# A change to a kernel

A Trainium2 kernel in raw Bass. Each change is traced through the code before it is run; then its result is given, and at the end why.

## The inputs

From the reference program:

~~~python
kernel_name = 'mk_cond_seq_d1_seqx_r2_4bd396'
~~~

The reference program's inputs, by name, type and shape:

~~~text
x: float32 [8, 1024, 512]
cond_1024: float32 [8, 512]
L0_cond_Wqkv: float32 [512, 1536]
L0_cond_Wproj: float32 [512, 512]
L0_cond_bproj: float32 [512]
L0_cond_W1: float32 [512, 2048]
L0_cond_b1: float32 [2048]
L0_cond_W2: float32 [2048, 512]
L0_cond_b2: float32 [512]
L0_cond_g1: float32 [512]
L0_cond_be1: float32 [512]
L0_cond_g2: float32 [512]
L0_cond_be2: float32 [512]
L0_cond_Wada: float32 [512, 3072]
L0_cond_bada: float32 [3072]
~~~

## The kernel

This version passes the check below. Parts that the changes do not touch are left out, as marked.

~~~python
from contextlib import ExitStack
import concourse.bass as bass
from concourse import mybir
ALU = mybir.AluOpType
ACT = mybir.ActivationFunctionType
AX_X = mybir.AxisListType.X
F32 = mybir.dt.float32
F32R = mybir.dt.float32r
P = 128
EPS = 1e-5
MASKED = -1e30
LOWEST = -3e38
GH = 4
HALF = 512
QUART = 256
NCH = 20
SLOTS = NCH // 2
BODY_STEPS = 2 * NCH
BODY_SLOTS = 2 * SLOTS
ERING = 8
SRING = 2
XB = 512
NXR = XB // P
AHEAD = 3
A_TURNS = 4
A_NV, A_NQK = 4, 8
# ... lines 27 to 31 left out
HIGH = (1, 0)
LOW = (0, 1)
QK_RING = 4
V_RING = 4
# ... lines 36 to 49 left out
RA = 256
OUT_LAG = 3
ATT_AT, ATT_SPLIT_AT, BASE_AT = 0, 1, 4
INVERT_AT = {5: 0, 9: 1, 14: 2, 15: 3}
PROJECT_AT = (5, 6)
RESIDUAL_AT = (6, 7)
# ... lines 56 to 64 stand in the diff
        for kt in range(2 * quarter + 2):
            q0 = max(QUART * quarter, P * kt)
            out.append((quarter, kt, q0, QUART * (quarter + 1) - q0))
    return out
MAXES = (
# ... lines 70 to 79 left out
NMX = len(MAXES)
# ... lines 81 to 83 left out
CHUNKS = score_chunks()
DIAG = [c for c, (_, kt, q0, _) in enumerate(CHUNKS) if q0 == P * kt]
DIAG_SLOTS = [i for i in range(SLOTS) if 2 * i in DIAG]
OTHER_SLOTS = [i for i in range(SLOTS) if i not in DIAG_SLOTS]
LAST_SLOT = {CHUNKS[2 * i][0]: i for i in DIAG_SLOTS}
# ... lines 89 to 104 left out
def wait(eng, sem, value):
    if isinstance(value, int) and value <= 0:
        return
    eng.wait_ge(sem, value)
def build(nc, x, cond, Wqkv, Wproj, bproj, W1, b1, W2, b2, g1, be1, g2, be2, Wada, bada, out):
    B, T, D = x.shape
    H, HD = 16, 32
    F = W1.shape[1]
    KT = D // P
    FT = F // P
    ROWS = B * T
    QK3 = 3 * D
    SCALE = float(HD) ** -0.5
    IPB = H // GH
    NIT = B * IPB
    NU = NIT // 2
    NXB = ROWS // XB
    NA = ROWS // RA
    NR = RA // P
    KTN = T // P
    assert NIT == NA == 32 and NXB == NU == 16 and KT == 4 and NR == 2 and T == 1024 and IPB == 4
    x_rows = x.rearrange("b t d -> (b t) d")
    out_rows = out.rearrange("b t d -> (b t) d")
    qk_dram = nc.dram_tensor("qk_split", (2, IPB, P, 2, ROWS), F32, kind="Internal").ap()
    v_dram = nc.dram_tensor("values", (ROWS, D), F32, kind="Internal").ap()
    o_dram = nc.dram_tensor("attended", (D, ROWS), F32, kind="Internal").ap()
    s_dram = nc.dram_tensor("sums", (H, ROWS), F32, kind="Internal").ap()
    mod_dram = nc.dram_tensor("modulation", (6, B, D), F32, kind="Internal").ap()
    with ExitStack() as keep:
        sems = {}
        def sem(name):
            if name not in sems:
                sems[name] = keep.enter_context(nc.semaphore(name))
            return sems[name]
        def sb(stack, name, shape, dt=F32):
            return stack.enter_context(nc.sbuf_tensor(name, shape, dt))
        def sb_full_low(stack, name, shape):
            with nc.sbuf_tensor(name + "_full", shape, F32) as full:
                pass
            return full, sb(stack, name + "_l", shape, F32R)
        def psum(stack, name, shape):
            return stack.enter_context(nc.psum_tensor(name, shape, F32))
        ident = sb(keep, "ident", [P, P])
        coef = sb(keep, "coef", [P, 4, B, KT])
        b1c = sb(keep, "b1c", [P, FT])
        gb = sb(keep, "gb", [P, 4, KT])
        power = sb(keep, "power", [P, NXR])
        att = ExitStack()
        wqkv_h = sb(att, "wqkv_h", [P, KT, QK3], F32R)
        wqkv, wqkv_l = sb_full_low(att, "wqkv", [P, KT, QK3])
        xin = sb(att, "xin", [P, NXR, D])
# ... lines 156 to 167 stand in the diff
        e = sb(att, "e", [P, ERING, GH, QUART])
        qst = sb(att, "qst", [P, 2, GH, HALF], F32R)
        es = sb(att, "es", [P, SRING, GH, QUART])
        xn_first = es[:].rearrange("p s h q -> p (s h q)").rearrange("p (r d) -> p r d", r=NXR)
        with ExitStack() as setup:
# ... lines 173 to 184 stand in the diff
        psS = psum(att, "psS", [P, GH, HALF])
        psT = psum(att, "psT", [P, 2, HALF])
        psA = psum(att, "psA", [P, 2, HALF])
        psO = psA[:, 0, :]
        att.close()
        mlp = ExitStack()
        NP1 = (F + D) * KT // 1024
        wa_h = sb(mlp, "w1p_h", [P, NP1, 1024], F32R)
        wa, wa_l = sb_full_low(mlp, "w1p", [P, NP1, 1024])
        w1_h, w1_l = (t[:, 0:KT * F // 1024].rearrange("p a b -> p (a b)").rearrange("p (k f) -> p k f", k=KT)
# ... lines 195 to 221 stand in the diff
        m_loaded = [sem(f"m_loaded{s}") for s in range(2)]
        max_loaded = [sem(f"max_loaded{s}") for s in range(2)]
        v_loaded = [sem(f"v_loaded{s}") for s in range(2)]
        qk_stored = [sem(f"qk_stored{s}") for s in range(QK_RING)]
        v_stored = [sem(f"v_stored{s}") for s in range(V_RING)]
        o_stored = [sem(f"o_stored{s}") for s in range(2)]
        A_NLO = A_NQK
        w1_v = W1.rearrange("(k p) (h f) -> p k h f", p=P, h=2)
        w2_v = W2.rearrange("(k p) d -> p k d", p=P)
        wp_v = Wproj.rearrange("(k p) d -> p k d", p=P)
# ... lines 232 to 239 stand in the diff
            i = u * 2 + ahead
            return i // IPB, i % IPB
# ... lines 242 to 262 left out
        def _(sp):
# ... lines 264 to 267 left out
                sp.dma_start(gb[:, n], v).then_inc(sem("small_loaded"), 16)
            sp.dma_start(b1c[:], b1).then_inc(sem("small_loaded"), 16)
# ... lines 270 to 288 left out
                  .then_inc(sem("mod_stored"), 16)
# ... lines 290 to 298 left out
                sp.wait_ge(sem("o_copied"), i * 4 + n + 1)
# ... lines 300 to 314 left out
                wait(sp, sem("scores_ready"),
                     u * (2 * BODY_STEPS) + (ahead - 1) * (2 * NCH) + (4 * (LAST_SLOT[p] + 1) if p else 0))
# ... lines 317 to 320 left out
                wait(sp, sem("scores_ready"), u * (2 * BODY_STEPS) + (ahead - 1) * (2 * NCH) + 4 * (LAST_SLOT[p] + 1))
# ... lines 322 to 324 left out
            def load_max(u, ahead):
# ... lines 326 to 329 left out
                wait(sp, sem("max_formed"), u * (2 * NMX) + (ahead - 1) * NMX)
                past(sp, "sp")
                for tile, kind in ((kmx, K), (qmx, Q)):
                    src = qk_dram[kind, hg, :, HIGH[kind]] if isinstance(u, int) else \
# ... lines 334 to 336 left out
            def load_v(u, ahead):
# ... lines 338 to 343 left out
                src = v_dram[bass.ds(b * T, T)].rearrange("(k p) c -> p k c", p=P)
# ... lines 345 to 348 left out
            for ia in range(2):
                for n in range(A_NV, A_ITEMS):
# ... lines 351 to 354 left out
                    if ia == 1 and n == A_NV + IPB:
                        store_modulation(2, 6)
                        sp.wait_ge(sem("mod_stored"), 32)
# ... lines 358 to 364 left out
                load_q(0, 0, p)
            load_max(0, 1)
# ... lines 367 to 372 stand in the diff
                if isinstance(u, int) and u == NU - 1:
                    src = wp_v[:, 2 * q:2 * q + 2]
                    dst = wa[:, n].rearrange("p (k d) -> p k d", k=2)
                else:
                    src = w1_v[:, bass.ds((u - PIECE_BODY) * 2 + q // 2, 1), q % 2].rearrange("p k f -> p (k f)")
                    dst = wa[:, bass.ds(n, 1)].rearrange("p a f -> p (a f)")
                sp.dma_start(dst, src).then_inc(sem(f"w1p_loaded{q}"), 16)
            def body(u, with_a, with_ln, after_a, pieces):
                last = isinstance(u, int) and u == NU - 1
                for s in range(BODY_STEPS):
# ... lines 383 to 400 left out
                    if item and item[1] >= A_NV:
                        a_store(*item)
                    if with_ln and s in LOAD_X_AT:
# ... lines 404 to 409 stand in the diff
            body(NU - AHEAD - 1, True, False, True, 0)
            body(NU - AHEAD, False, False, True, 4)
            body(NU - 2, False, False, False, 4)
            body(NU - 1, False, False, False, 2)
            o_store(NU - 1, 1, 2)
# ... lines 415 to 461 stand in the diff
            with sp.Fori(1, NA // 2 - 1) as uu:
                for par in range(2):
                    during(uu * 2 + par, par, True, True)
# ... lines 465 to 467 left out
            for par in range(2):
                sp.wait_ge(sem(f"out_stored{par}"), 16 * (NA // 2))
        @block.tensor
        def _(pe):
            pe.wait_ge(sem("ident_ready"), 1)
            pe.wait_ge(sem("silu_ready"), 1)
            for k in range(KT):
                mm = pe.transpose(psA[:, 0, k * B:(k + 1) * B], csb[:, 3, k * P:(k + 1) * P], ident[0:B, 0:B])
            mm.then_inc(sem("cond_turned"), 1)
            pe.wait_ge(sem("cond_copied"), 1)
            def modulation(first, end):
                for n in range(first, end + 1):
                    if n < end:
                        pe.wait_ge(sem(f"wada_loaded{n}"), 16)
                        wait(pe, sem("mod_ready"), n - 1)
                        for k in range(KT):
                            mm = pe.matmul(psT[0:B, n % 2, :], sT[:, k, :], wada[:, n, k, :],
                                           start=(k == 0), stop=(k == KT - 1))
                        mm.then_inc(sem("mod_formed"), 1)
                    if n > first:
                        pe.wait_ge(sem("mod_ready"), n)
                        for k in range(KT):
                            c = ((n - 1) * KT + k) * B
                            mm = pe.transpose(psS[:, int(n > 2), c:c + B], mod[:, n - 1, k * P:(k + 1) * P], ident[0:B, 0:B])
# ... lines 492 to 543 left out
                    wait(pe, sem("m_turned"), i)
# ... lines 545 to 551 left out
                mm.then_inc(sem("max_formed"), 1)
# ... lines 553 to 566 left out
                wait(pe, sem("exp_done"), u * (2 * BODY_STEPS) + (first - 1 if with_a or first < 3 else first - 2))
# ... lines 568 to 572 left out
                mm.then_inc(sem("scores_ready"), 1)
            def added_sums(u, t):
                h, i = divmod(t, SLOTS)
                pe.wait_ge(sem("added"), (u * 2 + h) * SLOTS + i + 1)
                past(pe, "pe")
                for hd in range(GH):
                    mm = pe.matmul(psO[HD * hd:HD * (hd + 1), QUART:2 * QUART], ones[:],
# ... lines 580 to 582 left out
            def values(u, t):
# ... lines 584 to 589 left out
                if CHUNKS[2 * i][1] == 0:
                    wait(pe, sem("o_copied"), it * 4 + 3 - CHUNKS[2 * i][0])
                if i in DIAG_SLOTS:
                    pe.wait_ge(sem("masked"), it * len(DIAG) + 2 * DIAG_SLOTS.index(i) + 2)
                else:
                    pe.wait_ge(sem("exp_done"), (u * BODY_STEPS + 2 * t + 2) * 2)
                past(pe, "pe")
                for d in range(2):
                    quarter, kt, q0, w = CHUNKS[2 * i + d]
                    c = q0 - QUART * quarter
                    for hd in range(GH):
                        mm = pe.matmul(psO[HD * hd:HD * (hd + 1), c:c + w], vst[:, h, kt, HD * hd:HD * (hd + 1)],
                                       e[:, (2 * t + d) % ERING, hd, 0:w], start=(kt == 0), stop=True,
                                       skip_group_check=True)
                if i in DIAG_SLOTS:
                    for hd in range(GH):
                        mm = pe.matmul(psO[HD * hd:HD * (hd + 1), QUART:QUART + P], ones[:],
                                       e[:, 2 * t % ERING, hd, 0:P], start=False, stop=True, skip_group_check=True)
                    pe.wait_ge(sem("added"), it * SLOTS + i + 1)
                    past(pe, "pe")
                    for hd in range(GH):
# ... lines 611 to 616 stand in the diff
                    h, r = divmod(s, NCH)
                    ahead = u == 0 and s == 0
# ... lines 619 to 638 left out
                        values(u, t - 1)
                    if late:
# ... lines 641 to 646 stand in the diff
                if ia == 0:
                    pe.wait_ge(sem("wqkv_lo"), KT // 2)
# ... lines 649 to 664 left out
            for u in range(1, NU - AHEAD - 1):
                body(u, True, True)
            body(NU - AHEAD - 1, True, False)
# ... lines 668 to 699 stand in the diff
            def mlp_out(u, m):
                if isinstance(u, int) and u == 0 and m % 2 == 0:
                    pe.wait_ge(sem("w2_lo"), m // 2 + 1)
                pe.wait_ge(sem("h_lo"), u * FT + m + 1)
                for r in range(NR):
# ... lines 705 to 711 stand in the diff
            def rows(u, par, prepare):
                for m in range(FT):
                    hidden(u, par, m)
                    if prepare:
                        if m in PROJECT_AT:
                            project(u + 1, 1 - par, PROJECT_AT.index(m))
                        if m == TURN2_AT:
                            turn2(u + 1)
                    if m >= OUT_LAG:
# ... lines 721 to 730 stand in the diff
                for par in range(2):
                    rows(uu * 2 + par, par, True)
            rows(NA - 2, 0, True)
# ... lines 734 to 737 left out
        def _(act):
            act.wait_ge(sem("cond_loaded"), 16)
            act.activation(csb[:, 1], csb[:, 0], ACT.Exp, scale=-1.0).then_inc(sem("cond_exp"), 1)
# ... lines 741 to 743 left out
            def a_modulate(ia, k, alone):
                b = ia // 2
                act.wait_ge(sem("a_turned"), ia * A_TURNS + k + 1)
                ca, cb = (coef[:, w, b, k:k + 1] if isinstance(ia, int) else
# ... lines 748 to 750 left out
            def a_copy(ia, n, alone):
                if n < A_NV:
                    wait(act, v_stored[n % V_RING], (ia * (A_NV // V_RING) + n // V_RING) * 16)
                    dst, src = vout[:, n % V_RING], psA[:, item_bank(n, alone), :]
                else:
                    m = n - A_NV
                    wait(act, qk_stored[m % QK_RING], (ia * (A_NQK // QK_RING) + m // QK_RING) * 16)
                    dst, src = qk_hl[:, m % QK_RING, LOW[m // IPB]], psA[:, item_bank(n, alone), :]
                act.wait_ge(sem("a_formed"), ia * A_ITEMS + n + 1)
                act.activation(dst, src, ACT.Copy).then_inc(sem("a_copied"), 1)
            def exps(u, s, with_a):
# ... lines 762 to 765 left out
                for hp in range(2):
                    act.wait_ge(sem("scores_ready"), (u * BODY_STEPS + s) * 2 + hp + 1)
                    act.activation(e[:, s % ERING, 2 * hp:2 * hp + 2, 0:w], score_bank(s, hp, with_a)[:, :, 0:w],
                                   ACT.Exp, scale=SCALE).then_inc(sem("exp_done"), 1)
            def o_copy(u, it, n):
                i = u * 2 + it
                wait(act, o_stored[n % 2], i * 64 + n // 2 * 32)
                act.wait_ge(sem("pv_done"), i * SLOTS + LAST_SLOT[3 - n] + 1)
                act.activation(o_sb[:, n % 2, :], psO, ACT.Copy).then_inc(sem("o_copied"), 1)
# ... lines 775 to 779 left out
            def v_store(ia, n):
                act.wait_ge(sem("a_copied"), ia * A_ITEMS + n + 1)
                past(act, "act")
                act.dma_start(v_dram[bass.ds(ia * XB + n * P, P)], vout[:, n]).then_inc(v_stored[n], 16)
            def place_max(u, ahead, half):
                wait(act, sem("scores_ready"),
                     u * (2 * BODY_STEPS) + (ahead - 1) * (2 * NCH) + 4 * (LAST_SLOT[2 * half] + 1))
                act.wait_ge(sem("m_turned"), u * 2 + ahead + 1)
# ... lines 788 to 793 stand in the diff
                    h, r = divmod(s, NCH)
                    exps(u, s, with_a)
# ... lines 796 to 804 left out
                        a_copy(u + AHEAD, item_ended(s), False)
                    if with_ln and s in TURN_AT:
# ... lines 807 to 812 stand in the diff
            act.wait_ge(sem("coef_ready"), 1)
            for k in range(A_TURNS):
# ... lines 815 to 826 left out
            body(NU - AHEAD - 1, True, False, True, 0)
            body(NU - AHEAD, False, False, True, 4)
# ... lines 829 to 852 stand in the diff
                act.activation(h_full[:, m % 4, :], psH[:, m % 4, 0:RA], ACT.Gelu, bias=b1c[:, m:m + 1])\
# ... lines 854 to 864 stand in the diff
                for par in range(2):
                    rows(uu * 2 + par, par, True)
            rows(NA - 2, 0, True)
            rows(NA - 1, 1, False)
        @block.vector
        def _(dve):
            dve.memset(mx[:], LOWEST).then_inc(sem("mx_set"), 1)
            dve.memset(kst[96:97].bitcast(F32), -1.0).then_inc(sem("kst_set"), 1)
# ... lines 873 to 877 left out
            dve.tensor_tensor(csb[:, 3], csb[:, 0], csb[:, 2], ALU.mult).then_inc(sem("silu_ready"), 1)
            def wqkv_low(k):
                dve.wait_ge(sem("wqkv_hi"), k + 1)
                dve.tensor_tensor(wqkv_l[:, k, :], wqkv[:, k, :], wqkv_h[:, k, :].bitcast(F32),
                                  ALU.subtract).then_inc(sem("wqkv_lo"), 1)
# ... lines 883 to 947 left out
                dve.wait_ge(sem("max_formed"), i * NMX + n + 1)
# ... lines 949 to 966 left out
                dve.tensor_copy(m_row[:], psS[0:GH * KTN, 0, 0:P]).then_inc(sem("m_turned"), 1)
# ... lines 968 to 996 left out
            dve.wait_ge(sem("small_loaded"), 5 * 16)
# ... lines 998 to 1035 left out
            def invert(u, k):
                dve.wait_ge(sem("o_loaded"), 5 * 16 * (u + 1))
                dve.reciprocal(oin[:, 1, k], oin[:, 1, k]).then_inc(sem("sums_inverted"), 1)
# ... lines 1039 to 1051 stand in the diff
                dve.tensor_tensor(bias1[:, 0], bias1[:, 0], gate1[:], ALU.mult).then_inc(sem("bias1_ready"), 1)
                dve.wait_ge(sem("bias1_ready"), u + 1)
                dve.wait_ge(sem("xc_loaded"), 16 * (u + 1))
                dve.tensor_tensor(xc[:], xc[:], bias1[:].to_broadcast([P, NR, D]), ALU.add)\
                   .then_inc(sem("xc_based"), 1)
            def residual(u, par, r):
                dve.wait_ge(sem("projected"), u * NR + r + 1)
                wait(dve, sem("y_added"), 2 * (u - 1) + r - 1)
                dve.tensor_tensor(tmp[:, r], psP[:, r], gate1[:], ALU.mult).then_inc(sem("gated"), 1)
                dve.wait_ge(sem("gated"), u * NR + r + 1)
# ... lines 1062 to 1072 stand in the diff
                    past(dve, "dve")
                    dve.bn_aggr(aggr2[:, r], stats2[:, r]).then_inc(sem("ln2_aggr"), 1)
                dve.wait_ge(sem("ln2_aggr"), u * NR + NR)
                dve.tensor_scalar_add(veps2[:], aggr2[:, :, 1], EPS).then_inc(sem("ln2_veps"), 1)
# ... lines 1077 to 1098 stand in the diff
                dve.tensor_copy(h_h[:, m % 4, :], h_full[:, m % 4, :]).then_inc(sem("h_hi"), 1)
            def finish(u, par):
# ... lines 1101 to 1112 stand in the diff
                if m == ATT_SPLIT_AT:
                    attended_split(u, par)
                if m == BASE_AT:
# ... lines 1116 to 1130 left out
            def rows(u, par, prepare, inverts):
# ... lines 1132 to 1137 left out
                    if inverts and m in INVERT_AT:
                        invert(u + 2, INVERT_AT[m])
            for k in range(KT):
# ... lines 1141 to 1149 stand in the diff
                for par in range(2):
                    rows(uu * 2 + par, par, True, True)
            rows(NA - 2, 0, True, False)
# ... lines 1153 to 1155 left out
        def _(pool):
            pool.memset(ident[:], 0.0).then_inc(sem("pool_set"), 1)
            pool.memset(mask_q[:], 0.0).then_inc(sem("pool_set"), 1)
            pool.memset(power[:], -0.5).then_inc(sem("pool_set"), 1)
# ... lines 1160 to 1177 left out
            def mask(u, s):
                if s % NCH in DIAG:
                    pool.wait_ge(sem("exp_done"), (u * BODY_STEPS + s) * 2 + 2)
                    past(pool, "pool")
                    at = e[:, s % ERING, :, 0:P]
                    pool.affine_select(out=at, in_=at, compare_op=ALU.is_ge, fill=0.0, base=0,
                                       pattern=[[0, GH], [1, P]], channel_multiplier=-1).then_inc(sem("masked"), 1)
            def add(u, t):
                h, i = divmod(t, SLOTS)
                first, second, to = e[:, 2 * t % ERING], e[:, (2 * t + 1) % ERING], es[:, i % SRING]
                if i in DIAG_SLOTS:
                    pool.wait_ge(sem("masked"), (u * 2 + h) * len(DIAG) + 2 * DIAG_SLOTS.index(i) + 2)
                    first, second, to = first[:, :, P:QUART], second[:, :, 0:P], to[:, :, 0:P]
                else:
                    pool.wait_ge(sem("exp_done"), (u * BODY_STEPS + 2 * t + 2) * 2)
                last = (i - SRING) % SLOTS
                if last in DIAG_SLOTS:
                    wait(pool, sem("pv_done"), u * BODY_SLOTS + t - SRING + 1)
                else:
                    wait(pool, sem("summed"), (u * 2 + h) * len(OTHER_SLOTS) + OTHER_SLOTS.index(last) + 1)
                past(pool, "pool")
                pool.tensor_tensor(to, first, second, ALU.add).then_inc(sem("added"), 1)
            def piece_low(u, q, part):
                n = (u - PIECE_BODY) * 4 + q
                cols = slice(part * 512, (part + 1) * 512)
# ... lines 1203 to 1208 stand in the diff
                    if s % 2 == 1:
                        add(u, s // 2)
                    item = ended(u, s - 1, with_a, after_a)
                    if item:
# ... lines 1213 to 1218 stand in the diff
                            piece_low(u, q, part)
            a_rstd(0)
            for k in (1, 3):
# ... lines 1222 to 1232 left out
                body(u, True, True, True, 0)
            body(NU - AHEAD - 1, True, False, True, 0)
# ... lines 1235 to 1262 stand in the diff
            rows(NA - 1, False)
_INS = ['x', 'cond_1024', 'L0_cond_Wqkv', 'L0_cond_Wproj', 'L0_cond_bproj', 'L0_cond_W1', 'L0_cond_b1',
# ... lines 1265 to 1288 left out
~~~

## The check

Each version is built for the chip and then run in the instruction-level simulator with its race detector on. The run must end, and the outputs must be finite and agree with the reference within bounds. A version can fail by a data race, a semaphore race, a deadlock, NaN or inf, wrong values, a read of memory that it has not written, or a refusal by the build. The simulator fills memory that was never written with NaN and refuses most reads of bytes that still belong to an earlier tile.

## Change 1, to the kernel above

~~~diff
--- before.py
+++ after.py
@@ -56,9 +56,13 @@
 STATS_AT, RSTD_AT, NORM_AT, TURN2_AT, REST_AT = 8, 9, 10, 11, 11
 ROWS_HI_AT, ROWS_LO_AT = 12, 13
 FINISH_AT = OUT_LAG - 1
+FIRST_LOAD_AT, FIRST_RELOAD_AT = 14, 30
+FIRST_PROJECT_AT, FIRST_TURN2_AT, FIRST_RSTD_AT, FIRST_MODULATE_AT = (25, 26), 35, 33, 37
+W2_SHIFT, W2_EARLY, W2_EARLY_AT = 4, 2, 36
 PIECE_BODY = 13
 PIECE_AT = {7: 0, 15: 1, 23: 2, 31: 3}
 PIECE_LOW_LAG = 2
+SMALL = 128 + 32 + 24 + 8 + 4 + 4 + 32 + 64 + 32 + 128
 def score_chunks():
     out = []
     for quarter in reversed(range(4)):
@@ -156,12 +160,6 @@
         xm_h = sb(att, "xm_h", [P, KT, XB], F32R)
         xm_l = sb(att, "xm_l", [P, KT, XB], F32R)
         qk_hl = sb(att, "qk_hl", [P, QK_RING, 2, XB])
-        mask_q = sb(att, "mask_q", [P, 1, 1, P])
-        sT = sb(att, "sT", [P, KT, B])
-        stats = sb(att, "stats", [P, NXR, 6])
-        aggr = sb(att, "aggr", [P, NXR, 2])
-        rstd = sb(att, "rstd", [P, NXR])
-        veps = sb(att, "veps", [P, NXR])
         vout = sb(att, "vout", [P, V_RING, D])
         with nc.sbuf_tensor("wada", [P, 6, KT, D], F32) as wada:
             pass
@@ -173,12 +171,18 @@
             bada_sb = sb(setup, "bada_sb", [B, 6, D])
             mod = sb(setup, "mod", [B, 6, D])
             csb = sb(setup, "csb", [B, 4, D])
-        kst = sb(att, "kst", [P, GH, T + QUART], F32R)
+        vst = sb(att, "vst", [P, 2, KTN, GH * HD])
         qmx = sb(att, "qmx", [P, 2, T], F32R)
         kmx = sb(att, "kmx", [P, 2, T], F32R)
-        vst = sb(att, "vst", [P, 2, KTN, GH * HD])
+        kst = sb(att, "kst", [P, GH, T + QUART], F32R)
+        o_sb = sb(att, "o_sb", [P, 2, HALF])
+        mask_q = sb(att, "mask_q", [P, 1, 1, P])
+        sT = sb(att, "sT", [P, KT, B])
+        stats = sb(att, "stats", [P, NXR, 6])
+        aggr = sb(att, "aggr", [P, NXR, 2])
+        rstd = sb(att, "rstd", [P, NXR])
+        veps = sb(att, "veps", [P, NXR])
         ones = sb(att, "ones", [P, HD])
-        o_sb = sb(att, "o_sb", [P, 2, HALF])
         mx = sb(att, "mx", [P, 2, GH, KTN])
         mxc = sb(att, "mxc", [P, 2, GH, KTN // 2])
         m_row = sb(att, "m_row", [GH * KTN, P], F32R)
@@ -195,27 +199,33 @@
                       for t in (wa_h, wa_l))
         wp_h, wp_l = (t[:, KT * F // 1024:NP1].rearrange("p a b -> p (a b)").rearrange("p (k d) -> p k d", k=KT)
                       for t in (wa_h, wa_l))
+        xc = sb(mlp, "xc", [P, NR, D])
+        gate1 = sb(mlp, "gate1", [P, D])
+        bias1 = sb(mlp, "bias1", [P, 1, D])
+        bias2 = sb(mlp, "bias2", [P, 1, D])
+        gate2_0 = sb(mlp, "gate2_0", [P, D])
+        tmp = sb(mlp, "tmp", [P, 2, D])
         w2_h = sb(mlp, "w2_h", [P, FT, D], F32R)
         w2_full, w2_l = sb_full_low(mlp, "w2", [P, FT, D])
+        x1_0 = sb(mlp, "x1_0", [P, NR, D])
         oin = sb(mlp, "oin", [P, 2, KT, RA])
-        a_h = sb(mlp, "a_h", [P, 2, KT, RA], F32R)
-        a_full, a_l = sb_full_low(mlp, "a", [P, 2, KT, RA])
-        xc = sb(mlp, "xc", [P, NR, D])
-        x1 = sb(mlp, "x1", [P, 2, NR, D])
-        gate1 = sb(mlp, "gate1", [P, D])
-        gate2 = sb(mlp, "gate2", [P, 2, D])
-        bias1 = sb(mlp, "bias1", [P, 1, D])
-        bias2 = sb(mlp, "bias2", [P, 1, D])
-        tmp = sb(mlp, "tmp", [P, 2, D])
+        a_h0 = sb(mlp, "a_h0", [P, KT, RA], F32R)
+        a_h1 = sb(mlp, "a_h1", [P, KT, RA], F32R)
+        a_full1, a_l1 = sb_full_low(mlp, "a1", [P, KT, RA])
+        x1_1 = sb(mlp, "x1_1", [P, NR, D])
         h_h = sb(mlp, "h_h", [P, 4, RA], F32R)
         h_full, h_l = sb_full_low(mlp, "h", [P, 4, RA])
+        gate2_1 = sb(mlp, "gate2_1", [P, 2, D])[:, 0]
+        sb(mlp, "beside", [P, SMALL])
+        a_full0, a_l0 = sb_full_low(mlp, "a0", [P, KT, RA])
+        a_h, a_full, a_l, x1, gate2 = (a_h0, a_h1), (a_full0, a_full1), (a_l0, a_l1), (x1_0, x1_1), (gate2_0, gate2_1)
         stats2 = sb(mlp, "stats2", [P, NR, 6])
         aggr2 = sb(mlp, "aggr2", [P, NR, 2])
         rstd2 = sb(mlp, "rstd2", [P, NR])
         veps2 = sb(mlp, "veps2", [P, NR])
+        psP = psum(mlp, "psP", [P, 2, D])
         psY = psum(mlp, "psY", [P, NR, D])
         psH = psum(mlp, "psH", [P, 4, D])
-        psP = psum(mlp, "psP", [P, 2, D])
         mlp.close()
         q_loaded = [sem(f"q_loaded{p}") for p in range(4)]
         k_loaded = [sem(f"k_loaded{p}") for p in range(4)]
@@ -232,8 +242,10 @@
         wq_v = Wqkv.rearrange("(k p) n -> p k n", p=P)
         wa_v = Wada.rearrange("(k p) n -> p k n", p=P)
         W2_PIECES = FT // 2
+        def w2_at(m):
+            return (m + W2_SHIFT) % FT
         def w2_piece(t, n):
-            return t[:, 2 * n:2 * n + 2, :]
+            return t[:, w2_at(2 * n):w2_at(2 * n) + 2, :]
         def past(eng, name):
             eng.sem_inc(sem(f"past_{name}"), 1)
         def group(u, ahead):
@@ -367,6 +379,54 @@
             load_v(0, 0)
             for n in range(A_NV, A_ITEMS):
                 a_store(AHEAD - 1, n)
+            def load_attended(u):
+                rows = bass.ds(u * RA, RA)
+                wait(sp, sem("att_ready"), u)
+                sp.dma_start(oin[:, 0], o_dram.rearrange("(k p) r -> p k r", p=P)[:, :, rows])\
+                  .then_inc(sem("o_loaded"), 16)
+                s_v = s_dram.rearrange("(k j) r -> j k r", j=GH)
+                for j in range(GH):
+                    sp.dma_start(oin[HD * j:HD * (j + 1), 1], s_v[j, :, rows].partition_broadcast(HD))\
+                      .then_inc(sem("o_loaded"), 16)
+            def load_gate(dst, m, u, done):
+                b = u // IPB
+                src = mod_dram[m, b] if isinstance(u, int) else \
+                    mod_dram[m, bass.ds(b, 1)].rearrange("a d -> (a d)")
+                sp.dma_start(dst, src.partition_broadcast(P)).then_inc(done, 16)
+            def load_x_gate(u):
+                wait(sp, sem("x1_based"), u)
+                load_gate(gate1[:], 2, u, sem("gate1_loaded"))
+                for dst, src in ((bias1[:, 0], bproj), (bias2[:, 0], b2)):
+                    sp.dma_start(dst, src.partition_broadcast(P)).then_inc(sem("gate1_loaded"), 16)
+                wait(sp, sem("turned2"), 2 * u)
+                sp.dma_start(xc[:], x_rows[bass.ds(u * RA, RA)].rearrange("(r p) d -> p r d", p=P))\
+                  .then_inc(sem("xc_loaded"), 16)
+            def load_gate2(u, par):
+                wait(sp, sem("y_added"), 2 * (u - 1) if not isinstance(u, int) or u > 0 else 0)
+                load_gate(gate2[par][:], 5, u, sem("gate2_loaded"))
+            def store_rows(u, par):
+                sp.wait_ge(sem("y_added"), 2 * u + 2)
+                sp.dma_start(out_rows[bass.ds(u * RA, RA)].rearrange("(r p) d -> p r d", p=P), x1[par][:])\
+                  .then_inc(sem(f"out_stored{par}"), 16)
+            def during(u, par, stores, loads):
+                if stores:
+                    store_rows(u - 1, 1 - par)
+                load_gate2(u + 1, 1 - par)
+                if loads:
+                    load_attended(u + 2)
+                    load_x_gate(u + 2)
+            def load_first():
+                for n in range(2):
+                    sp.wait_ge(o_stored[n], 64 * IPB)
+                sp.wait_ge(sem("max_formed"), NIT * NMX)
+                load_attended(0)
+                for n in range(QK_RING):
+                    sp.wait_ge(qk_stored[n], NXB * A_NQK // QK_RING * 16)
+                for n in range(V_RING):
+                    sp.wait_ge(v_stored[n], NXB * A_NV // V_RING * 16)
+                sp.wait_ge(sem("mod_stored"), 32)
+                load_x_gate(0)
+                load_gate2(0, 0)
             def load_piece(u, q):
                 n = (u - PIECE_BODY) * 4 + q
                 sp.wait_ge(sem("a_formed"), NXB * A_ITEMS)
@@ -404,6 +464,10 @@
                         load_x(u + AHEAD + 1, LOAD_X_AT.index(s))
                     if s in (1, 2, 3, 4) and s - 1 < pieces:
                         load_piece(u, s - 1)
+                    if last and s == FIRST_LOAD_AT:
+                        load_first()
+                    if last and s == FIRST_RELOAD_AT:
+                        load_attended(1)
             body(0, True, True, False, 0)
             with sp.Fori(1, NU - AHEAD - 1) as u:
                 body(u, True, True, True, 0)
@@ -415,47 +479,6 @@
             o_store(NU - 1, 1, 3)
             for n in range(2):
                 sp.wait_ge(o_stored[n], 64 * NIT)
-            def load_attended(u):
-                rows = bass.ds(u * RA, RA)
-                wait(sp, sem("att_ready"), u)
-                sp.dma_start(oin[:, 0], o_dram.rearrange("(k p) r -> p k r", p=P)[:, :, rows])\
-                  .then_inc(sem("o_loaded"), 16)
-                s_v = s_dram.rearrange("(k j) r -> j k r", j=GH)
-                for j in range(GH):
-                    sp.dma_start(oin[HD * j:HD * (j + 1), 1], s_v[j, :, rows].partition_broadcast(HD))\
-                      .then_inc(sem("o_loaded"), 16)
-            def load_gate(dst, m, u, done):
-                b = u // IPB
-                src = mod_dram[m, b] if isinstance(u, int) else \
-                    mod_dram[m, bass.ds(b, 1)].rearrange("a d -> (a d)")
-                sp.dma_start(dst, src.partition_broadcast(P)).then_inc(done, 16)
-            def load_x_gate(u):
-                wait(sp, sem("x1_based"), u)
-                load_gate(gate1[:], 2, u, sem("gate1_loaded"))
-                for dst, src in ((bias1[:, 0], bproj), (bias2[:, 0], b2)):
-                    sp.dma_start(dst, src.partition_broadcast(P)).then_inc(sem("gate1_loaded"), 16)
-                wait(sp, sem("turned2"), 2 * u)
-                sp.dma_start(xc[:], x_rows[bass.ds(u * RA, RA)].rearrange("(r p) d -> p r d", p=P))\
-                  .then_inc(sem("xc_loaded"), 16)
-            def load_gate2(u, par):
-                wait(sp, sem("y_added"), 2 * (u - 1) if not isinstance(u, int) or u > 0 else 0)
-                load_gate(gate2[:, par], 5, u, sem("gate2_loaded"))
-            def store_rows(u, par):
-                sp.wait_ge(sem("y_added"), 2 * u + 2)
-                sp.dma_start(out_rows[bass.ds(u * RA, RA)].rearrange("(r p) d -> p r d", p=P), x1[:, par])\
-                  .then_inc(sem(f"out_stored{par}"), 16)
-            def during(u, par, stores, loads):
-                if stores:
-                    store_rows(u - 1, 1 - par)
-                load_gate2(u + 1, 1 - par)
-                if loads:
-                    load_attended(u + 2)
-                    load_x_gate(u + 2)
-            load_attended(0)
-            sp.wait_ge(sem("mod_stored"), 32)
-            load_x_gate(0)
-            load_gate2(0, 0)
-            load_attended(1)
             load_x_gate(1)
             during(0, 0, False, True)
             during(1, 1, True, True)
@@ -611,6 +634,27 @@
                         mm = pe.matmul(psO[HD * hd:HD * (hd + 1), QUART + P:2 * QUART], ones[:],
                                        es[:, i % SRING, hd, 0:P], start=False, stop=True, skip_group_check=True)
                 mm.then_inc(sem("pv_done"), 1)
+            def project(u, par, r):
+                if isinstance(u, int) and u == 0 and r == 0:
+                    pe.wait_ge(sem("w1p_lo"), 2 * NP1)
+                    pe.wait_ge(sem("m_turned"), NIT)
+                pe.wait_ge(sem("att_lo"), u + 1)
+                wait(pe, sem("y2_done"), 2 * (u - 1) + r + 1 if not isinstance(u, int) or u > 0 else 0)
+                n = 0
+                for k in range(KT):
+                    for a, w in ((a_h, wp_h), (a_h, wp_l), (a_l, wp_h)):
+                        mm = pe.matmul(psP[:, r, :], a[par][:, k, r * P:(r + 1) * P], w[:, k, :],
+                                       start=(n == 0), stop=(n == 3 * KT - 1))
+                        n += 1
+                mm.then_inc(sem("projected"), 1)
+            def turn2(u):
+                pe.wait_ge(sem("xn2_ready"), u + 1)
+                for n in range(2):
+                    for k in range(2):
+                        for r in range(NR):
+                            mm = pe.transpose(psP[:, n, k * RA + r * P:k * RA + (r + 1) * P],
+                                              xc[:, r, (2 * n + k) * P:(2 * n + k + 1) * P], ident[:])
+                    mm.then_inc(sem("turned2"), 1)
             def body(u, with_a, with_ln):
                 last = isinstance(u, int) and u == NU - 1
                 for s in range(BODY_STEPS):
@@ -641,6 +685,10 @@
                         a_item(u + AHEAD, *at, False, with_ln)
                     if with_ln and s == TURN_AT[-1]:
                         a_turn(u + AHEAD + 1, A_TURNS - 1, False)
+                    if last and s in FIRST_PROJECT_AT:
+                        project(0, 0, FIRST_PROJECT_AT.index(s))
+                    if last and s == FIRST_TURN2_AT:
+                        turn2(0)
             for k in range(A_TURNS):
                 a_turn(0, k, True)
             for ia in range(AHEAD):
@@ -668,32 +716,18 @@
             for u in range(NU - AHEAD, NU):
                 body(u, False, False)
             values(NU - 1, BODY_SLOTS - 1)
-            def project(u, par, r):
-                pe.wait_ge(sem("att_lo"), u + 1)
-                wait(pe, sem("y2_done"), 2 * (u - 1) + r + 1 if not isinstance(u, int) or u > 0 else 0)
-                n = 0
-                for k in range(KT):
-                    for a, w in ((a_h, wp_h), (a_h, wp_l), (a_l, wp_h)):
-                        mm = pe.matmul(psP[:, r, :], a[:, par, k, r * P:(r + 1) * P], w[:, k, :],
-                                       start=(n == 0), stop=(n == 3 * KT - 1))
-                        n += 1
-                mm.then_inc(sem("projected"), 1)
-            def turn2(u):
-                pe.wait_ge(sem("xn2_ready"), u + 1)
-                for n in range(2):
-                    for k in range(2):
-                        for r in range(NR):
-                            mm = pe.transpose(psP[:, n, k * RA + r * P:k * RA + (r + 1) * P],
-                                              xc[:, r, (2 * n + k) * P:(2 * n + k + 1) * P], ident[:])
-                    mm.then_inc(sem("turned2"), 1)
             def hidden(u, par, m):
                 if m == 0:
                     pe.wait_ge(sem("rows_lo"), u + 1)
+                if isinstance(u, int) and u == 0 and m == 0:
+                    pe.wait_ge(sem("exp_done"), NU * BODY_STEPS * 2)
+                if isinstance(u, int) and u == 0 and m == 2:
+                    pe.wait_ge(sem("o_copied"), 4 * NIT)
                 wait(pe, sem("gelu_done"), u * FT + m - 3)
                 n = 0
                 for k in range(KT):
                     for w, a in ((w1_h, a_h), (w1_h, a_l), (w1_l, a_h)):
-                        mm = pe.matmul(psH[:, m % 4, 0:RA], w[:, k, m * P:(m + 1) * P], a[:, par, k, :],
+                        mm = pe.matmul(psH[:, m % 4, 0:RA], w[:, k, m * P:(m + 1) * P], a[par][:, k, :],
                                        start=(n == 0), stop=(n == 3 * KT - 1))
                         n += 1
                 mm.then_inc(sem("hidden_ready"), 1)
@@ -705,7 +739,7 @@
                     if m == 0:
                         wait(pe, sem("gated2"), 2 * u - 1 + r if not isinstance(u, int) or u > 0 else 0)
                     for n, (a, w) in enumerate(((h_h, w2_h), (h_h, w2_l), (h_l, w2_h))):
-                        mm = pe.matmul(psY[:, r, :], a[:, m % 4, r * P:(r + 1) * P], w[:, m, :],
+                        mm = pe.matmul(psY[:, r, :], a[:, m % 4, r * P:(r + 1) * P], w[:, w2_at(m), :],
                                        start=(m == 0 and n == 0), stop=(m == FT - 1 and n == 2),
                                        skip_group_check=True)
                 mm.then_inc(sem("mlp_done"), 1)
@@ -721,10 +755,6 @@
                         mlp_out(u, m - OUT_LAG)
                     elif not (isinstance(u, int) and u == 0):
                         mlp_out(u - 1, FT + m - OUT_LAG)
-            pe.wait_ge(sem("w1p_lo"), 2 * NP1)
-            for r in range(NR):
-                project(0, 0, r)
-            turn2(0)
             for par in range(2):
                 rows(par, par, True)
             with pe.Fori(1, NA // 2 - 1) as uu:
@@ -788,6 +818,22 @@
                 past(act, "act")
                 act.dma_start(qst[96:97, half].rearrange("a j q -> a (j q)").bitcast(F32),
                               m_row[16 * half:16 * half + 16, :].bitcast(F32)).then_inc(m_loaded[half], 16)
+            def modulate2(u, par):
+                b = u // IPB
+                for n in range(2):
+                    act.wait_ge(sem("turned2"), 2 * u + n + 1)
+                    for k in range(2):
+                        kk = 2 * n + k
+                        ca, cb = (coef[:, w, b, kk:kk + 1] if isinstance(u, int) else
+                                  coef[:, w, bass.ds(b, 1), kk] for w in (2, 3))
+                        a = act.activation(a_full[par][:, kk, :], psP[:, n, k * RA:(k + 1) * RA],
+                                           ACT.Identity, scale=ca, bias=cb)
+                    a.then_inc(sem("y2_done"), 1)
+            def w2_load(n):
+                act.dma_start(w2_piece(w2_full, n), w2_v[:, 2 * n:2 * n + 2, :]).then_inc(sem(f"w2_loaded{n}"), 16)
+            def w2_high(n):
+                act.wait_ge(sem(f"w2_loaded{n}"), 16)
+                act.activation(w2_piece(w2_h, n), w2_piece(w2_full, n), ACT.Copy).then_inc(sem("w2_hi"), 1)
             def body(u, with_a, with_ln, after_a, pieces):
                 last = isinstance(u, int) and u == NU - 1
                 for s in range(BODY_STEPS):
@@ -807,6 +853,14 @@
                         a_modulate(u + AHEAD + 1, TURN_AT.index(s), False)
                     if s in PIECE_AT and PIECE_AT[s] < pieces:
                         piece_high(u, PIECE_AT[s])
+                    if last and s == W2_EARLY_AT:
+                        act.wait_ge(sem("scores_ready"), (u * BODY_STEPS + NCH) * 2 + 4 * (LAST_SLOT[2] + 1))
+                        past(act, "act")
+                        for n in range(W2_EARLY):
+                            w2_load(n)
+                    if last and s == FIRST_MODULATE_AT:
+                        act.wait_ge(sem("small_loaded"), 5 * 16)
+                        modulate2(0, 0)
             for k in range(KT):
                 act.wait_ge(sem(f"wqkv_loaded{k}"), 16)
                 act.activation(wqkv_h[:, k, :], wqkv[:, k, :], ACT.Copy).then_inc(sem("wqkv_hi"), 1)
@@ -829,24 +883,11 @@
             body(NU - 2, False, False, False, 4)
             body(NU - 1, False, False, False, 2)
             o_copy(NU - 1, 1, 2)
+            act.wait_ge(sem("added"), NIT * SLOTS)
+            w2_high(0)
             o_copy(NU - 1, 1, 3)
-            for n in range(2):
-                act.wait_ge(o_stored[n], 64 * NIT)
-            for n in range(W2_PIECES):
-                if n == 0:
-                    act.wait_ge(sem("o_loaded"), 5 * 16)
-                act.dma_start(w2_piece(w2_full, n), w2_piece(w2_v, n)).then_inc(sem(f"w2_loaded{n}"), 16)
-            def modulate2(u, par):
-                b = u // IPB
-                for n in range(2):
-                    act.wait_ge(sem("turned2"), 2 * u + n + 1)
-                    for k in range(2):
-                        kk = 2 * n + k
-                        ca, cb = (coef[:, w, b, kk:kk + 1] if isinstance(u, int) else
-                                  coef[:, w, bass.ds(b, 1), kk] for w in (2, 3))
-                        a = act.activation(a_full[:, par, kk, :], psP[:, n, k * RA:(k + 1) * RA],
-                                           ACT.Identity, scale=ca, bias=cb)
-                    a.then_inc(sem("y2_done"), 1)
+            for n in range(W2_EARLY, W2_PIECES):
+                w2_load(n)
             def gelu(u, m):
                 wait(act, sem("mlp_done"), u * FT + m - 3)
                 act.wait_ge(sem("hidden_ready"), u * FT + m + 1)
@@ -854,11 +895,11 @@
                    .then_inc(sem("gelu_done"), 1)
             def rows(u, par, prepare):
                 for m in range(FT):
+                    if isinstance(u, int) and u == 0 and m % 2 == 1 and m + 1 < FT:
+                        w2_high((m + 1) // 2)
                     gelu(u, m)
                     if prepare and m == TURN2_AT:
                         modulate2(u + 1, 1 - par)
-            act.wait_ge(sem("small_loaded"), 5 * 16)
-            modulate2(0, 0)
             for par in range(2):
                 rows(par, par, True)
             with act.Fori(1, NA // 2 - 1) as uu:
@@ -1039,13 +1080,13 @@
             def attended(u, par):
                 dve.wait_ge(sem("sums_inverted"), KT * (u + 1))
                 wait(dve, sem("hidden_ready"), (u - 1) * FT if not isinstance(u, int) or u > 1 else 0)
-                dve.tensor_tensor(a_full[:, par], oin[:, 0], oin[:, 1], ALU.mult)\
+                dve.tensor_tensor(a_full[par][:], oin[:, 0], oin[:, 1], ALU.mult)\
                    .then_inc(sem("att_ready"), 1)
             def attended_split(u, par):
                 dve.wait_ge(sem("att_ready"), u + 1)
-                dve.tensor_copy(a_h[:, par], a_full[:, par]).then_inc(sem("att_hi"), 1)
+                dve.tensor_copy(a_h[par][:], a_full[par][:]).then_inc(sem("att_hi"), 1)
                 dve.wait_ge(sem("att_hi"), u + 1)
-                dve.tensor_tensor(a_l[:, par], a_full[:, par], a_h[:, par].bitcast(F32), ALU.subtract)\
+                dve.tensor_tensor(a_l[par][:], a_full[par][:], a_h[par][:].bitcast(F32), ALU.subtract)\
                    .then_inc(sem("att_lo"), 1)
             def base(u):
                 dve.wait_ge(sem("gate1_loaded"), 48 * (u + 1))
@@ -1062,11 +1103,11 @@
                 if r == 0:
                     dve.wait_ge(sem("xc_based"), u + 1)
                     wait(dve, sem(f"out_stored{par}"), (u // 2) * 16 if isinstance(u, int) else u * 8 - 8 * par)
-                dve.tensor_tensor(x1[:, par, r], xc[:, r], tmp[:, r], ALU.add).then_inc(sem("x1_step"), 1)
+                dve.tensor_tensor(x1[par][:, r], xc[:, r], tmp[:, r], ALU.add).then_inc(sem("x1_step"), 1)
             def statistics(u, par):
                 for r in range(NR):
                     dve.wait_ge(sem("x1_step"), u * NR + r + 1)
-                    dve.bn_stats(stats2[:, r], x1[:, par, r]).then_inc(sem("ln2_stats"), 1)
+                    dve.bn_stats(stats2[:, r], x1[par][:, r]).then_inc(sem("ln2_stats"), 1)
             def deviation(u):
                 for r in range(NR):
                     dve.wait_ge(sem("ln2_stats"), u * NR + r + 1)
@@ -1077,22 +1118,22 @@
             def norm(u, par):
                 dve.wait_ge(sem("ln2_rstd"), u + 1)
                 for r in range(NR):
-                    a = dve.tensor_scalar(xc[:, r], x1[:, par, r], aggr2[:, r, 0:1], rstd2[:, r:r + 1],
+                    a = dve.tensor_scalar(xc[:, r], x1[par][:, r], aggr2[:, r, 0:1], rstd2[:, r:r + 1],
                                           ALU.subtract, ALU.mult)
                 a.then_inc(sem("xn2_ready"), 1)
             def rest(u, par):
                 dve.wait_ge(sem("gate2_loaded"), 16 * (u + 1))
-                dve.tensor_tensor(bias2[:, 0], bias2[:, 0], gate2[:, par], ALU.mult).then_inc(sem("bias2_ready"), 1)
+                dve.tensor_tensor(bias2[:, 0], bias2[:, 0], gate2[par][:], ALU.mult).then_inc(sem("bias2_ready"), 1)
                 dve.wait_ge(sem("bias2_ready"), u + 1)
                 dve.wait_ge(sem("xn2_ready"), u + 1)
-                dve.tensor_tensor(x1[:, par], x1[:, par], bias2[:].to_broadcast([P, NR, D]), ALU.add)\
+                dve.tensor_tensor(x1[par][:], x1[par][:], bias2[:].to_broadcast([P, NR, D]), ALU.add)\
                    .then_inc(sem("x1_based"), 1)
             def rows_high(u, par):
                 dve.wait_ge(sem("y2_done"), 2 * u + 2)
-                dve.tensor_copy(a_h[:, par], a_full[:, par]).then_inc(sem("rows_hi"), 1)
+                dve.tensor_copy(a_h[par][:], a_full[par][:]).then_inc(sem("rows_hi"), 1)
             def rows_low(u, par):
                 dve.wait_ge(sem("rows_hi"), u + 1)
-                dve.tensor_tensor(a_l[:, par], a_full[:, par], a_h[:, par].bitcast(F32), ALU.subtract)\
+                dve.tensor_tensor(a_l[par][:], a_full[par][:], a_h[par][:].bitcast(F32), ALU.subtract)\
                    .then_inc(sem("rows_lo"), 1)
             def hidden_high(u, m):
                 dve.wait_ge(sem("gelu_done"), u * FT + m + 1)
@@ -1101,12 +1142,12 @@
                 dve.wait_ge(sem("mlp_done"), (u + 1) * FT)
                 for r in range(NR):
                     wait(dve, sem("x1_step"), u * NR + r + 1)
-                    dve.tensor_tensor(tmp[:, r], psY[:, r], gate2[:, par], ALU.mult).then_inc(sem("gated2"), 1)
+                    dve.tensor_tensor(tmp[:, r], psY[:, r], gate2[par][:], ALU.mult).then_inc(sem("gated2"), 1)
                 for r in range(NR):
                     dve.wait_ge(sem("gated2"), u * NR + r + 1)
                     if r == 0:
                         dve.wait_ge(sem("x1_based"), u + 1)
-                    dve.tensor_tensor(x1[:, par, r], x1[:, par, r], tmp[:, r], ALU.add).then_inc(sem("y_added"), 1)
+                    dve.tensor_tensor(x1[par][:, r], x1[par][:, r], tmp[:, r], ALU.add).then_inc(sem("y_added"), 1)
             def prepare_step(u, par, m):
                 if m == ATT_AT:
                     attended(u, par)
@@ -1141,9 +1182,10 @@
                 invert(0, k)
             for m in range(FT):
                 prepare_step(0, 0, m)
-                if m == BASE_AT:
+                if m == REST_AT:
                     for k in range(KT):
                         invert(1, k)
+            dve.wait_ge(sem("scores_ready"), NU * BODY_STEPS * 2)
             for par in range(2):
                 rows(par, par, True, True)
             with dve.Fori(1, NA // 2 - 1) as uu:
@@ -1203,6 +1245,9 @@
                 pool.wait_ge(sem("w1p_hi"), n + 1)
                 low(wa_l[:, bass.ds(n, 1), cols], wa[:, bass.ds(n, 1), cols], wa_h[:, bass.ds(n, 1), cols])\
                     .then_inc(sem("w1p_lo"), 1)
+            def rstd_2(u):
+                pool.wait_ge(sem("ln2_veps"), u + 1)
+                pool.tensor_tensor(rstd2[:], veps2[:], power[:, 0:NR], ALU.pow).then_inc(sem("ln2_rstd"), 1)
             def body(u, with_a, with_ln, after_a, pieces):
                 for s in range(BODY_STEPS):
                     mask(u, s)
@@ -1213,6 +1258,8 @@
                         a_low(*item)
                     if with_ln and s == LN_AGGR_AT:
                         a_rstd(u + AHEAD + 1)
+                    if isinstance(u, int) and u == NU - 1 and s == FIRST_RSTD_AT:
+                        rstd_2(0)
                     for part in range(2):
                         q = PIECE_AT.get(s - PIECE_LOW_LAG - 2 * part)
                         if q is not None and q < pieces:
@@ -1235,28 +1282,20 @@
             body(NU - AHEAD, False, False, True, 4)
             body(NU - 2, False, False, False, 4)
             body(NU - 1, False, False, False, 2)
-            def w2_split(n):
-                pool.wait_ge(sem(f"w2_loaded{n}"), 16)
-                pool.tensor_scalar(w2_piece(w2_h, n), w2_piece(w2_full, n), 1.0, 1.0, ALU.mult, ALU.mult)\
-                    .then_inc(sem("w2_hi"), 1)
+            def w2_low(n):
                 pool.wait_ge(sem("w2_hi"), n + 1)
                 low(w2_piece(w2_l, n), w2_piece(w2_full, n), w2_piece(w2_h, n)).then_inc(sem("w2_lo"), 1)
-            def rstd_2(u):
-                pool.wait_ge(sem("ln2_veps"), u + 1)
-                pool.tensor_tensor(rstd2[:], veps2[:], power[:, 0:NR], ALU.pow).then_inc(sem("ln2_rstd"), 1)
             def hidden_low(u, m):
                 pool.wait_ge(sem("h_hi"), u * FT + m + 1)
                 low(h_l[:, m % 4, :], h_full[:, m % 4, :], h_h[:, m % 4, :]).then_inc(sem("h_lo"), 1)
             def rows(u, prepare):
                 for m in range(FT):
                     hidden_low(u, m)
+                    if isinstance(u, int) and u == 0 and m % 2 == 1 and m + 1 < FT:
+                        w2_low((m + 1) // 2)
                     if prepare and m == RSTD_AT:
                         rstd_2(u + 1)
-            for n in range(W2_PIECES // 2):
-                w2_split(n)
-            rstd_2(0)
-            for n in range(W2_PIECES // 2, W2_PIECES):
-                w2_split(n)
+            w2_low(0)
             rows(0, True)
             with pool.Fori(1, NA - 1) as u:
                 rows(u, True)
~~~

### Trace

1. Hunks in order.
   - New constants, W2_SHIFT, SMALL.
   - `mask_q`..`veps` move behind `kst` and `o_sb`; `vst`, `qmx`, `kmx`, `kst` are reordered.
   - MLP buffers are reordered; `a`, `x1`, `gate2` become pairs; `beside` pads; psP goes from banks 6-7 to 0-1, psY to 2-3, psH to 4-7.
   - `w2_at` rotates W2 rows.
   - SP's loaders move up; `load_first` runs at s=14 and `load_attended(1)` at s=30 of the last body.
   - PE's project (25, 26) and turn2 (35) move in; `hidden` gains two waits.
   - ACT takes the early W2 loads, `w2_high` and modulate2 (37).
   - DVE indexes the pairs, inverts at REST_AT and waits for all scores.
   - Pool takes rstd_2 (33) and `w2_low`.

2. Attention layout, bytes from the end of `keep`. The asserts give B=8, KT=4; ten W1/Wproj pieces give F=2048.
   - wqkv_h 0, wqkv_l 24576, xin 49152, xm_h 57344, xm_l 65536, qk_hl 73728, vout 90112.
   - e 98304, qst 131072, es 147456, vst 155648, qmx 163840, kmx 172032, kst 180224, o_sb 200704.
   - Small tensors 204800 to 206624, exactly 456 floats.

3. MLP layout.
   - wa_h 0, wa_l 40960, xc 81920, gate1 86016, bias1 88064, bias2 90112, gate2_0 92160, tmp 94208 to 98304.
   - w2_h 98304 (all of e), w2_l 131072 (qst, es, vst).
   - x1_0 163840, oin 167936, a_h0 176128 (qmx and kmx).
   - a_h1 180224, a1, x1_1, h_h, h up to 200704 (kst).
   - gate2_1 over o_sb, `beside` over the small tensors, a0 206624 to 210720, then 80 bytes.
   - With 1168 of `keep` the sum is 211968. The Trainium skill's SBUF page leaves about 208 KiB = 212992, so roughly 1 KiB remains. It fits.

4. Could padding of the 16-byte `rstd` and `veps` push m_row past 206624, under a0? The printed lines show no padding, and SMALL counts raw floats. It stays a small unknown.

5. Setup aliases: bada_sb 155648, mod 167936, csb 180224, all on 8 partitions. The early `dve.memset(kst[96:97]...)` now lies over csb's columns, but on partition 96, so it is disjoint. kmx now covers mod. Its load reads stored K and Q. SP waits `mod_stored` 32 at n=8 of ia=1, before the first `load_max`. The initial load_max calls' surroundings are partly left out.

6. `load_first`. oin, x1_0 and a_h0 replace qmx and kmx: `sp.wait_ge(sem("max_formed"), NIT * NMX)` ends PE's reads. xc, the gates and biases replace qk_hl and vout: the qk_stored (512 each) and v_stored (256 each) waits end the stores. tmp is first written in residual, after base waited on gate1_loaded, which follows those waits. For the data, `o_stored` 64*4 covers items 0-3, batch 0, which holds rows 0-511, so load_attended(0) and (1) both read finished o_dram and s_dram. o_copy's waits on `i * 64` order earlier stores ahead of later increments. load_attended(2) comes after the 64*NIT waits.

7. Does SP block in a cycle at s=14? Item 31's maxima must form before its scores at s=20, and their load waits for `max_formed` of earlier items, so PE likely needs no SP load after 14 for them. The load call's own step is left out.

8. The last-body chain: SP 14, DVE invert, attended, split; PE project 25/26; residual, statistics; Pool rstd 33; norm; PE turn2 35; ACT modulate 37.
   - project waits w1p_lo 20: Pool's last piece part is at 15+2+2=19.
   - Pool reaches 33 after `add(16)`, slot 6, which needs slot 4 (t=14) summed. PE at 35 is past t=14 by about two slots, so turn2 does not hold Pool back.
   - ACT at 37 waits for turned2, which needs only exps up to about 35.
   - rows_high (m=12) waits y2_done. The inverts before it need SP's s=30, whose wait is att_ready 1, already given. No cycle appears.

9. psP in banks 0-1 during scoring. score_bank is left out. The printed evidence: m_row is copied from `psS[0:GH * KTN, 0, 0:P]`, so bank 0 serves the maxima. The exp_done waits allow two score buffers with A and three without; psS 2-3, psT and the freed psA bank 7 would suffice, since two heads of 256 fill one bank. project waits `m_turned` NIT, after which DVE has finished the maxima. The PSUM page makes a same-bank access by two engines an error, so this matters most. It closes on that reading only.

10. hidden m=0 waits all exps, freeing banks 4, 5 and 7; banks 2-3 are behind project's `m_turned` wait. Bank 6 is psO, which is psH slot 2: m=2 waits `o_copied` 128. m=0 and 1 write banks 4 and 5 while ACT copies bank 6. No clash.

11. Early W2 loads. n=0,1 map to rows 4-7, bytes 139264 to 147456, exactly qst half 1. The wait is 1240 + 4*(6+1): quarters 3 and 2 of item 31 are scored, and place_max uses the same release for half 1. The later pieces (es, vst, qst half 0) follow o_copy n=3, whose pv_done counts every slot, and `added` 320. The removed o_stored waits guarded o_sb, which w2 does not cover.

12. `w2_high(0)` writes w2_h rows 4-5, bytes 106496 to 110592, e slot 2, last holding s=34 (slot 7). o_copy n=2 waited pv_done for slot 8, so PE has read slot 7, and `added` NIT*SLOTS ends Pool's reads. Pieces 1-7 come after n=3.

13. W2 flow: ACT highs 1..7 at m=1,3..13; Pool lows behind hidden_low at the same m. mlp_out(0,2) needs w2_lo 2, given at Pool m=1; mlp_out(0,14) needs 8, given at m=13. gelu(0,13) waits mlp_done 10, i.e. outputs 0-9, which need w2_lo 5, from m=9. No cycle. PE reads through `w2_at(m)`, matching `w2_piece`.

14. kst heirs: a_h1, a1 and x1_1 are first written in rows(0), after DVE's `scores_ready` 1280. h follows hidden, itself behind every score. gate2_1 is loaded in during(0), after the final o_stored waits.

15. Operands: `a_full[par][:]`, `x1[par][:, r]` and `gate2[par][:]` keep their old shapes. ACT Copy into F32R mirrors the `wqkv_h` copy and writes fp32 data on SBUF. rstd_2 is defined before its body call.

16. Forecast. Every new overlap in the printed lines has a closing wait, and the W2 order and the last-body chain both run through. The riskiest access is project into banks 0-1 among the scores, closed by `pe.wait_ge(sem("m_turned"), NIT)` given the unseen bank map. Residual risk is a race there, or at a0's edge.

Verdict before the run: it passes the check (chance of passing: 80 in 100).

### Result

The version failed with a data race.

~~~text
RaceCondition: Single-core race (core 0)
WRITE(a0_full) without proper synchronization with prior op READ(m_row) that updates m_loaded1 to 512, but this WRITE only waited on m_loaded1 >= 496. The prior op is SDMA packets on HWDGE queue of Activation (qActDynamicHW) engines 0,1,2,3,4,5,6,7,8,9,10,11,12,13,14,15 (#126 on engine 0).
Prior Instruction I-20947 : ACT DMACopy out=[dt.float32@qst_set+395264:[[4096, 1], [128, 16], [1, 128]]] in=[dt.float32@m_row_set+2048:[[128, 16], [1, 1], [1, 128]]] queue=qActDynamicHW mode=Copy oob_is_err=True cce_op=AluOpType.bypass single_packet=False ant_dge_precooked=False  update:S[m_loaded1]+=16
Current Instruction I-22715 : DVE TensorTensor wait:S[sums_inverted]>=4 out=[dt.float32@a0_full_set:[[1024, 128], [1, 1024]]] in=[dt.float32@oin_set:[[2048, 128], [1, 1024]], dt.float32@oin_set+1024:[[2048, 128], [1, 1024]]] op=AluOpType.mult  update:S[att_ready]++1
~~~

## Trying a fix

Step 4 found this edge. With 32-byte slots, the likely rule, the 16-byte `rstd` and `veps` add 32 bytes, so `m_row` ends at 206656 while `a0` starts at 206624. Item 31's `m_loaded1` 512 read overlaps `attended(0)`'s write, ordered only behind 496. `SMALL` must count both slots.

~~~diff
--- before.py
+++ after.py
@@ -63,5 +63,5 @@
 PIECE_AT = {7: 0, 15: 1, 23: 2, 31: 3}
 PIECE_LOW_LAG = 2
-SMALL = 128 + 32 + 24 + 8 + 4 + 4 + 32 + 64 + 32 + 128
+SMALL = 128 + 32 + 24 + 8 + 8 + 8 + 32 + 64 + 32 + 128
 def score_chunks():
     out = []
~~~

`SMALL` becomes 464 floats, 1856 bytes, so `a0` starts at 206656, where the padded `m_row` ends, and no wait is needed. The total grows by 32 bytes, against roughly 900 left when the other small tensors are padded too. A slot size above 32 bytes would leave an overlap, and a later race may have been hidden by this one. Chance of passing: 86 in 100.

The patched version passed the check.

The run confirms that eight more floats clear `a0` of `m_row`; the patched version was not run on a chip. It prints no addresses, so the 32-byte slot stays inferred, but both results agree with it: without padding the failing layout has no overlap, and 64-byte slots would leave one behind the same wait. This cures the fault and adds no wait; it gives up 32 bytes and no overlap in time. No second hidden race appeared, and the printed code shows no other such sum to mend.

## Why change 1 failed

A reserved gap orders nothing: it must be as long as the allocated extent of what it clears, padding included. The 32-byte rule is printed in neither the code nor the message; the repair implies it.

Before the change, `load_attended(0)` followed `sp.wait_ge(o_stored[n], 64 * NIT)`, so `attended` came after all scoring. `load_first` waits for the final counts of `max_formed`, `qk_stored` and `v_stored`, but its `o_stored` waits cover only the first four items, and it has no wait for item 31's read of `m_row`, which follows `max_formed`. With the failing addresses a chip could send damaged maxima to `qst`.

The trace in hindsight. Step 4 asked the right question and dropped it: "The printed lines show no padding, and SMALL counts raw floats." That took the change's own constant as proof of the layout it was meant to match. The two 16-byte entries were the ones to test. Step 14 listed the heirs of `kst`, but no step asked what orders `a0`'s first write, which can now run during the last body, behind the last read of `m_row`.

Steps 2 and 3 carry the same error. With 32-byte padding the small tensors end at 206656, `keep` takes 1184 and the last four MLP tensors 160, so the failing total is 212064, not 211968. The patched version takes 212096, still below about 208 KiB. Step 16 named `a0`'s edge only as residual risk, and its claim that every new overlap has a closing wait fails there. Step 13 has a harmless slip: Pool gives `w2_lo` 5 with `w2_low(4)` at m=7, not m=9; its finding of no cycle stands.

To carry over. When a change reserves space by a hand-made sum so that a new tensor clears older ones, add up both layouts with each tensor padded as the allocator pads it; entries shorter than the padding unit break a raw sum. If the margin is zero, look for the wait that would order the first write anyway.
